# A change to a kernel

A Trainium2 kernel in raw Bass. Each change is traced through the code before it is run; then its result is given, and at the end why.

## The inputs

From the reference program:

~~~python
kernel_name = 'mk_flamingo_gated_d1_seqx_r4_d0d2cd'
~~~

The reference program's inputs, by name, type and shape:

~~~text
x: float32 [4, 512, 512]
ctx_512: float32 [4, 512, 128]
g_xattn: float32 [1]
g_ffn: float32 [1]
L0_xattn_W: float32 [1, 256]
L0_xattn_b: float32 [1]
L0_ffn_gate_w: float32 [16, 512]
L0_ffn_gate_up_packed: int32 [16, 64, 768]
L0_ffn_gate_up_scales: float32 [16, 4, 768]
L0_ffn_down_packed: int32 [16, 48, 512]
L0_ffn_down_scales: float32 [16, 3, 512]
L0_ffn_shared_gate_up_packed: int32 [64, 768]
L0_ffn_shared_gate_up_scales: float32 [4, 768]
L0_ffn_shared_down_packed: int32 [48, 512]
L0_ffn_shared_down_scales: float32 [3, 512]
~~~

## The kernel

This version passes the check below. Parts that the changes do not touch are left out, as marked.

~~~python
import math
from contextlib import ExitStack
import concourse.bass as bass
from concourse import mybir
F32, F16 = mybir.dt.float32, mybir.dt.float16
I32, U16 = mybir.dt.int32, mybir.dt.uint16
ALU = mybir.AluOpType
ACT = mybir.ActivationFunctionType
AX = mybir.AxisListType.X
P = 128
LN_EPS = 1e-5
P_ASEM = 0.6
TOP_K = 4
NIB = 8
NIB_HALF = NIB // 2
X_SCALE = 2.0 ** 4
W_SCALE = 2.0 ** 8
R_SCALE = 2.0 ** 6
CODE_SCALE = 2.0 ** 14
SPLITTER = 2.0 ** 15 + 1
def gated_xattn_moe(nc, x, ctx_512, g_xattn, g_ffn, xattn_w, xattn_b, gate_w, gu_packed, gu_scales,
                    dn_packed, dn_scales, sh_gu_packed, sh_gu_scales, sh_dn_packed, sh_dn_scales, out):
    B, S, H = x.shape
    D = ctx_512.shape[2]
    E = gu_packed.shape[0]
    GU = gu_packed.shape[2]
    I = GU // 2
    NT = B * S // P
    TB = S // P
    HC = H // P
    IC = I // P
    GR = H // NIB
    G_GU = gu_scales.shape[1]
    RG = P // NIB
    NE = E + 1
    T = B * S
    ROW = H + E
    KMAX = T // P
    SLOTS = T * TOP_K // P + E
    DUMP = T
# ... lines 41 to 44 left out
    gu_s_dram = nc.dram_tensor("gu_scale_halves", (2, NE, G_GU, GU), F16, kind="Internal").ap()
    rows_dram = nc.dram_tensor("token_rows", (T + P, ROW), F32, kind="Internal").ap()
    dn_s_dram = nc.dram_tensor("dn_scale_halves", (2, NE, IC, H), F16, kind="Internal").ap()
    with ExitStack() as ctx:
        def sb(name, shape, dt):
            return ctx.enter_context(nc.sbuf_tensor(name, shape, dt))
        def psum(name, shape, dt):
            return ctx.enter_context(nc.psum_tensor(name, shape, dt))
        def sem(name):
            return ctx.enter_context(nc.semaphore(name))
        X = sb("X", [P, NT, H], F32)
        xT = sb("xT", [P, NT, 2, HC, P], F16)
        wgu = sb("wgu", [P, 2, 2, HC, GU], F16)
        wdn = sb("wdn", [P, 2, 2, IC, H], F16)
        gu_raw = sb("gu_raw", [P, 2, GU], I32)
        dn_raw = sb("dn_raw", [P, 2, IC, H], I32)
        gu_sc = sb("gu_sc", [P, 2, 2, GU], F16)
        dn_sc = sb("dn_sc", [P, 2, 2, IC, H], F16)
        gu_half = sb("gu_half", [P, GU], U16)
        dq_sign = sb("dq_sign", [P, GU], U16)
        dq_mag = sb("dq_mag", [P, GU], U16)
        dq_code = sb("dq_code", [P, GU], F16)
        dn_bits = sb("dn_bits", [P, H], I32)
        dn_code = sb("dn_code", [P, H], F16)
        dn_shift = sb("dn_shift", [P, 1], I32)
# ... lines 70 to 113 left out
        tick = sb("tick", [P, 1], F32)
        pool_tick = sb("pool_tick", [P, 1], F32)
        cw = sb("cw", [P, NT, E], F32)
        shared_w = sb("shared_w", [P, 1], F32)
# ... lines 118 to 133 left out
        at = [2 * ROW]
        def in_room_b(shape, dt):
            n = math.prod(shape[1:])
            piece = room_b[:, at[0]:at[0] + n]
            at[0] += n
            assert at[0] <= B * S
            if dt != F32:
                piece = piece.bitcast(dt)
            return piece.rearrange("p (a b) -> p a b", a=shape[1]) if len(shape) == 3 else piece
# ... lines 143 to 160 left out
        tiles_f = sb("tiles_f", [P, E], F32)
# ... lines 162 to 165 left out
        parts_i = sb("parts_i", [P, E], I32)
        later_i = sb("later_i", [P, E], I32)
# ... lines 168 to 173 left out
        wslot = sb("wslot", [P, 2, E], F32)
# ... lines 175 to 192 left out
        ld_w = [sem("ld_w0"), sem("ld_w1")]
# ... lines 194 to 212 left out
        gwT_ready = sem("gwT_ready")
        lg_ps_ready = sem("lg_ps_ready")
        lgh_ready = sem("lgh_ready")
        lsub_ready = sem("lsub_ready")
        exp_ready = sem("exp_ready")
        half_ready = sem("half_ready")
        dq_ready = sem("dq_ready")
        gu_done = sem("gu_done")
        sg_done = sem("sg_done")
        act_done = sem("act_done")
        ah_done = sem("ah_done")
        al_done = sem("al_done")
        at_done = sem("at_done")
        aT_done = sem("aT_done")
        y_done = sem("y_done")
        acc_done = sem("acc_done")
        vs = sem("vector_step")
        dqs = sem("dequant_step")
        st_out = sem("st_out")
        st_rows = [sem("st_rows0"), sem("st_rows1")]
# ... lines 233 to 242 left out
        xTs_done = sem("xTs_done")
        wslot_done = sem("wslot_done")
        yev_done = sem("yev_done")
        added = sem("added")
# ... lines 247 to 249 left out
        def tile_order_h(ap):
            return ap.rearrange("p (c f r) -> p r f c", f=2, r=GR)
        def natural_h(ap):
            return ap.rearrange("p (r f c) -> p r f c", f=2, c=HC)
        def tile_order_i(ap):
            return ap.rearrange("p (t j r) -> p t r j", j=NIB, r=RG)
        def natural_i(ap):
            return ap.rearrange("p (t r j) -> p t r j", j=NIB, r=RG)
        def load_expert(sp, gp, dp, buf, n):
            for f in range(2):
                rows = slice(f * GR, (f + 1) * GR)
                sp.dma_start(gu_raw[rows, buf, :], gp).then_inc(ld_w[buf], 16)
                for hl in range(2):
                    for g in range(G_GU):
                        r0 = f * GR + g * RG
                        sp.dma_start(gu_sc[r0:r0 + RG, buf, hl, :],
                                     gu_s_dram[hl, n, g].unsqueeze(0).broadcast_to([RG, GU])).then_inc(ld_w[buf], 16)
            for j in range(NIB):
                sp.dma_start(dn_raw[j * RG:(j + 1) * RG, buf, :, :],
                             dp.rearrange("(t r) n -> r t n", r=RG)).then_inc(ld_w[buf], 16)
            for hl in range(2):
                sp.dma_start(dn_sc[:, buf, hl, :, :],
                             dn_s_dram[hl, n].unsqueeze(0).broadcast_to([P, IC, H])).then_inc(ld_w[buf], 16)
        LOADS = 2 * (1 + 2 * G_GU) + NIB + 2
        def loaded(n):
            return 16 * LOADS * (n // 2 + 1)
        POOL_CONST = 16
        SPLIT_STEPS = 10
        @block.sync
        def _(sp):
# ... lines 280 to 294 left out
            for hl in range(2):
                sp.dma_start(gu_s_dram[hl].rearrange("e g n -> (e g) n"), sc_h[:, hl, :]).then_inc(st_sc, 16)
                sp.dma_start(dn_s_dram[hl].rearrange("e g n -> (e g) n"), sd_h[:, hl, :]).then_inc(st_sc, 16)
            sp.wait_ge(st_sc, 64)
            load_expert(sp, sh_gu_packed, sh_dn_packed, 0, 0)
# ... lines 300 to 312 left out
            sp.dma_start(rows_dram[0:T, H:ROW].rearrange("(i p) e -> p i e", p=P), cw[:, :, :])\
                .then_inc(st_cw, 16)
            sp.wait_ge(dq_ready, 1)
            load_expert(sp, gu_packed[1], dn_packed[1], 0, 2)
            for b in range(B):
                sp.wait_ge(acc_done, (b + 1) * TB)
                sp.dma_start(out_t[b], X[:, b * TB:(b + 1) * TB, :]).then_inc(st_out, 16)
            sp.wait_ge(dq_ready, 2)
            load_expert(sp, gu_packed[2], dn_packed[2], 1, 3)
            with sp.Fori(1, E // 2 - 1) as h:
                sp.wait_ge(dq_ready, 2 * h + 1)
                load_expert(sp, gu_packed[2 * h + 1], dn_packed[2 * h + 1], 0, 2 * h + 2)
                sp.wait_ge(dq_ready, 2 * h + 2)
                load_expert(sp, gu_packed[2 * h + 2], dn_packed[2 * h + 2], 1, 2 * h + 3)
            sp.wait_ge(dq_ready, E - 1)
            load_expert(sp, gu_packed[E - 1], dn_packed[E - 1], 0, E)
            sp.wait_ge(st_out, 16 * (B + 1))
        @block.gpsimd
        def _(pool):
# ... lines 332 to 334 left out
            nc.gpsimd.memset(mhalf[:, :], -0.5).then_inc(pool_const, 1)
            nc.gpsimd.iota(dn_shift[:, :], [[0, 1]], base=P - 1, channel_multiplier=-1).then_inc(pool_const, 1)
            nc.gpsimd.memset(zeros[:, :], 0.0).then_inc(pool_const, 1)
            nc.gpsimd.memset(tri[:, :], 1.0).then_inc(pool_const, 1)
# ... lines 339 to 350 left out
            for n in range(2 * B):
                pool.wait_ge(ve_ready, n + 1)
                k = 0 if n < B else 1
                cols = slice((n % B) * TB, (n % B + 1) * TB)
                nc.gpsimd.tensor_tensor(rstd[:, k, cols], veps[:, k, cols], mhalf[:, cols], ALU.pow).then_inc(rstd_ready, 1)
            pool.wait_ge(rows_zero, 16)
            for b in range(2):
# ... lines 358 to 361 left out
            def hold_wait():
                nc.gpsimd.tensor_tensor(pool_tick[:, :], ones[:, 0:1], ones[:, 0:1], ALU.mult)
            def gather(s, b):
                col = pool.value_load(slot_i[0:1, 1, bass.ds(s, 1)], min_val=0, max_val=E * KMAX)
                if not isinstance(s, int) or s >= 2:
                    pool.wait_ge(tx_done, s - 1)
                    pool.wait_ge(wslot_done, s - 1)
                pool.wait_ge(route_ready, 1)
                nc.gpsimd.tensor_copy(idx_g[:, b:b + 1], tok[:, bass.ds(col, 1)]).then_inc(idx_g_ready, 1)
                pool.wait_ge(idx_g_ready, s + 1)
                hold_wait()
                nc.gpsimd.indirect_dma_start(xg[:, b, :], None, rows_dram[:, :],
                                             bass.IndirectOffsetOnAxis(idx_g[:, b:b + 1], 0)).then_inc(xg_ld[b], 16)
            def add(s, b):
                col = pool.value_load(slot_i[0:1, 1, bass.ds(s, 1)], min_val=0, max_val=E * KMAX)
                pool.wait_ge(yev_done, s + 1)
                if not isinstance(s, int) or s >= 1:
                    pool.wait_ge(added, 16 * s)
                pool.wait_ge(st_out, 16 * (B + 1))
                nc.gpsimd.tensor_copy(idx_s[:, b:b + 1], tok[:, bass.ds(col, 1)]).then_inc(idx_s_ready, 1)
                pool.wait_ge(idx_s_ready, s + 1)
                hold_wait()
                nc.gpsimd.indirect_dma_start(out[:, :], bass.IndirectOffsetOnAxis(idx_s[:, b:b + 1], 0), y_sb[:, b, :],
                                             None, compute_op=ALU.add).then_inc(added, 16)
            for s in range(4):
                gather(s, s % 2)
# ... lines 388 to 395 left out
        def _(a):
# ... lines 397 to 401 left out
            for hl in range(2):
                a.wait_ge(gwT_ps_ready, hl + 1)
                nc.scalar.activation(gwT[:, :, hl * E:(hl + 1) * E],
                                     tp_ps[hl][:, 0:HC * E // 2].bitcast(F16).rearrange("p (c e) -> p c e", e=E),
# ... lines 406 to 413 left out
            def split_x(i):
                a.wait_ge(xn_ready, i + 1)
                if i >= 2:
                    a.wait_ge(xT_ps_ready, i - 1)
                    a.wait_ge(st_rows[i % 2], 16 * (i // 2))
                nc.scalar.activation(tile_order_h(xhl[:, i % 2, 0, :]), natural_h(xn[:, i % 2, :]),
                                     ACT.Copy).then_inc(xh_ready, 1)
            def copy_xT(i):
                a.wait_ge(xT_ps_ready, i + 1)
                nc.scalar.activation(xT[:, i].rearrange("p a c t -> p (a c t)"), tp_ps[i % 2][:, :].bitcast(F16),
                                     ACT.Copy).then_inc(xT_ready, 1)
# ... lines 425 to 429 left out
            def route():
                a.wait_ge(lg_ps_ready, NT)
                nc.scalar.activation(lgh[:, :, :], lg_ps[:, :].rearrange("p (t k e) -> p t k e", k=2, e=E)[:, :, 1, :],
                                     ACT.Copy).then_inc(lgh_ready, 1)
                a.wait_ge(lsub_ready, 1)
                nc.scalar.activation(r_exp[:, :, :], lg[:, :, :], ACT.Exp).then_inc(exp_ready, 1)
            def activate(s, b):
                a.wait_ge(gu_done, s + 1)
                if not isinstance(s, int) or s >= 2:
                    a.wait_ge(act_done, s - 1)
                nc.scalar.activation(sg[:, b, :], g_ps[b][:, 0:I], ACT.Silu,
                                     scale=1.0 / (X_SCALE * W_SCALE)).then_inc(sg_done, 1)
                a.wait_ge(act_done, s + 1)
                if not isinstance(s, int) or s >= 2:
                    a.wait_ge(at_done, s - 1)
                nc.scalar.activation(tile_order_i(acth[:, b, 0, :]), natural_i(act[:, b, :]), ACT.Copy).then_inc(ah_done, 1)
            def copy_aT(s, b):
                a.wait_ge(at_done, s + 1)
                if not isinstance(s, int) or s >= 2:
                    a.wait_ge(y_done, s - 1)
                nc.scalar.activation(aT[:, b].rearrange("p a c t -> p (a c t)"), at_ps, ACT.Copy).then_inc(aT_done, 1)
            def take_rows(r, b):
                a.wait_ge(xg_ld[b], 8 * (r - b) + 16)
                if not isinstance(r, int) or r >= 2:
                    a.wait_ge(act_done, NT + r - 1)
                nc.scalar.activation(wslot[:, b, :], xg[:, b, H:ROW], ACT.Copy).then_inc(wslot_done, 1)
                a.wait_ge(tx_done, r + 1)
                if not isinstance(r, int) or r >= 2:
                    a.wait_ge(gu_done, NT + r - 1)
                nc.scalar.activation(xTs[:, b, :], xT_ps, ACT.Copy).then_inc(xTs_done, 1)
            def take_y(r, b):
                a.wait_ge(y_done, NT + r + 1)
                if not isinstance(r, int) or r >= 2:
                    a.wait_ge(added, 16 * (r - 1))
                nc.scalar.activation(y_sb[:, b, :], y_ps[b][:, :], ACT.Copy, scale=1.0 / W_SCALE).then_inc(yev_done, 1)
# ... lines 465 to 473 left out
            inner = a.value_load(pairs_i[0:1, 0:1], min_val=E // 2 - 2, max_val=SLOTS // 2 - 2)
            def slot(r, b, rows=True):
                copy_aT(r + (NT - 1), 1 - b)
                if rows:
                    take_rows(r + 1, 1 - b)
                activate(NT + r, b)
                if not isinstance(r, int) or r >= 1:
                    take_y(r - 1, 1 - b)
# ... lines 482 to 491 left out
        def _(v):
            count = [0]
            def step(ins, wait=True):
                count[0] += 1
                ins.then_inc(vs, 1)
                if wait:
                    v.wait_ge(vs, count[0])
            v.wait_ge(ld_sc, 64)
# ... lines 500 to 516 left out
            v.wait_ge(tg_ready, 1)
            step(nc.vector.tensor_scalar(tg[:, 2:3], tg[:, 0:1], P_ASEM, None, ALU.mult), wait=False)
            step(nc.vector.tensor_scalar(tg[:, 3:4], tg[:, 0:1], 1.0 - P_ASEM, None, ALU.mult))
            def norm_stats(st, agg, k, b):
                for i in range(b * TB, (b + 1) * TB):
                    step(nc.vector.bn_stats(st[:, i, :], X[:, i, :]))
                    step(nc.vector.bn_aggr(agg[:, i, :], st[:, i, :]))
                nc.vector.tensor_scalar(veps[:, k, b * TB:(b + 1) * TB], agg[:, b * TB:(b + 1) * TB, 1], LN_EPS, None,
                                        ALU.add).then_inc(ve_ready, 1)
            for b in range(B):
                v.wait_ge(ld_x[b], 16)
                norm_stats(stats, mv, 0, b)
            v.wait_ge(si_ps_ready, 1)
            nc.vector.tensor_scalar(si[:, :], si_ps[:, 0:NT], bias[:, 0:1], None, ALU.add).then_inc(si_ready, 1)
            v.wait_ge(rstd_ready, B)
            step(nc.vector.tensor_scalar(lnA[:, :], rstd[:, 0, :], tg[:, 3:4], None, ALU.mult))
            step(nc.vector.tensor_tensor(lnB[:, :], lnA[:, :], mv[:, :, 0], ALU.mult))
            step(nc.vector.tensor_scalar(lnB[:, :], lnB[:, :], -1.0, None, ALU.mult), wait=False)
            step(nc.vector.tensor_scalar(lnA[:, :], lnA[:, :], 1.0, None, ALU.add))
            for b in range(B):
                for i in range(b * TB, (b + 1) * TB):
# ... lines 538 to 540 left out
                    nc.vector.scalar_tensor_tensor(X[:, i, :], sig[:, i % 2, :], tg[:, 2:3], xmix[:, i % 2, :],
                                                   ALU.mult, ALU.add).then_inc(x1_ready, 1)
                    v.wait_ge(x1_ready, i + 1)
                norm_stats(stats2, mv2, 1, b)
# ... lines 545 to 556 left out
            def route():
# ... lines 558 to 561 left out
                for i in range(NT):
                    step(nc.vector.max(top8[:, i, :], lg[:, i, :]), wait=(i == NT - 1))
                kth = top8[:, :, TOP_K - 1:TOP_K].broadcast_to([P, NT, E])
                step(nc.vector.tensor_tensor(r_gt[:, :, :], lg[:, :, :], kth, ALU.is_gt), wait=False)
                step(nc.vector.tensor_tensor(r_eq[:, :, :], lg[:, :, :], kth, ALU.is_equal))
                nc.vector.tensor_tensor(lg[:, :, :], lg[:, :, :], top8[:, :, 0:1].broadcast_to([P, NT, E]),
                                        ALU.subtract).then_inc(lsub_ready, 1)
                step(nc.vector.tensor_reduce(r_need[:, :], r_gt[:, :, :], AX, ALU.add), wait=False)
                step(nc.vector.memset(r_keep[:, :, :], 1.0))
                step(nc.vector.memset(r_keep[:, :, 0:1], 0.0))
# ... lines 572 to 587 left out
            def ranks():
# ... lines 589 to 594 left out
                step(nc.vector.tensor_tensor(ranki.rearrange("p (e i) -> p e i", i=NT), rank,
                                             rt_ps[:, 0:NT * E].rearrange("p (i e) -> p e i", e=E), ALU.add))
                step(nc.vector.tensor_scalar(rankm, ranki, 7, None, ALU.logical_shift_right))
                step(nc.vector.tensor_copy(rank_k[:, :], rankm))
                step(nc.vector.tensor_scalar(ranki, ranki, P - 1, None, ALU.bitwise_and))
                step(nc.vector.scalar_tensor_tensor(rank_q[:, :, :], ranki.rearrange("p (e i) -> p e i", i=NT), 1.0,
                                                    r_gt[:, :, :].rearrange("p i e -> p e i"), ALU.add, ALU.mult))
                cells = values.rearrange("p (g k) -> p g k", k=KMAX)
                step(nc.vector.tensor_tensor(cells, rank_k[:, :].unsqueeze(2).broadcast_to([P, E * NT, KMAX]),
# ... lines 604 to 607 left out
            def tables():
                step(nc.vector.tensor_scalar(tiles_i[:, :], r_run[:, :, NT - 1], float(P - 1), None, ALU.add))
                step(nc.vector.tensor_scalar(tiles_i[:, :], tiles_i[:, :], 7, None, ALU.logical_shift_right))
                step(nc.vector.tensor_scalar(tiles_f[:, :], tiles_i[:, :], 1.0, None, ALU.max))
                step(nc.vector.tensor_tensor_scan(cum_f[:, :], ones[:, 0:E], tiles_f[:, :], 0.0, ALU.mult, ALU.add))
                step(nc.vector.tensor_copy(odd_i[:, :], cum_f[:, E - 1:E]))
                step(nc.vector.tensor_scalar(odd_i[:, :], odd_i[:, :], 1, None, ALU.bitwise_and))
                step(nc.vector.tensor_copy(odd_f[:, :], odd_i[:, :]))
                for t in (tiles_f, cum_f):
                    step(nc.vector.tensor_tensor(t[:, E - 1:E], t[:, E - 1:E], odd_f[:, :], ALU.add))
                step(nc.vector.tensor_copy(tiles_i[:, :], tiles_f[:, :]), wait=False)
                step(nc.vector.tensor_tensor(first_i[:, :], cum_f[:, :], tiles_f[:, :], ALU.subtract), wait=False)
                step(nc.vector.tensor_scalar(pairs_i[:, :], cum_f[:, E - 1:E], 0.5, -2.0, ALU.mult, ALU.add), wait=False)
                step(nc.vector.tensor_scalar(parts_i[:, :], tiles_f[:, :], float(PARTS), -1.0, ALU.min, ALU.mult))
                step(nc.vector.tensor_scalar(later_i[:, :], parts_i[:, :], -1.0, -1.0, ALU.mult, ALU.add), wait=False)
                step(nc.vector.tensor_scalar(parts_i[:, :], parts_i[:, :], float(PARTS + 1), None, ALU.add))
                by_expert = [P, SLOTS, E]
                step(nc.vector.tensor_tensor(slot_ge, iota_s[:, :].unsqueeze(2).broadcast_to(by_expert),
                                             cum_f[:, :].unsqueeze(1).broadcast_to(by_expert), ALU.is_ge))
                step(nc.vector.tensor_tensor(slot_nt, slot_ge, tiles_f[:, :].unsqueeze(1).broadcast_to(by_expert), ALU.mult))
                for k, t in enumerate((slot_ge, slot_nt)):
                    step(nc.vector.tensor_reduce(slot_f[:, k, :], t, AX, ALU.add))
                step(nc.vector.tensor_copy(slot_i[:, 0, :], slot_f[:, 0, :]), wait=False)
                step(nc.vector.scalar_tensor_tensor(slot_f[:, 1, :], slot_f[:, 0, :], float(KMAX), slot_f[:, 1, :],
                                                    ALU.mult, ALU.subtract))
                step(nc.vector.tensor_tensor(slot_i[:, 1, :], slot_f[:, 1, :], iota_s[:, :], ALU.add))
            def mark_places(e):
                if e >= 2:
                    v.wait_ge(list_ready, e - 1)
                nc.vector.tensor_tensor(onehot[:, e % 2], rank_q[:, e, :].unsqueeze(2).broadcast_to([P, NT, P]),
                                        iota_q[:, :].unsqueeze(1).broadcast_to([P, NT, P]),
                                        ALU.is_equal).then_inc(onehot_ready, 1)
            def lists():
                v.wait_ge(list_ready, E)
                ps = rt_ps[:, 0:E * KMAX]
                step(nc.vector.tensor_scalar(tok0, ps, 0.0, None, ALU.is_equal))
                step(nc.vector.scalar_tensor_tensor(tokf, tok0, dump_row[:, 0:1], ps, ALU.mult, ALU.add))
                step(nc.vector.tensor_scalar(tok[:, 0:E * KMAX], tokf, -1.0, None, ALU.add))
                step(nc.vector.tensor_scalar(tok[:, E * KMAX:], dump_row[:, :], -1.0, None, ALU.add))
                nc.vector.memset(tick[:, 0:1], 0.0).then_inc(route_ready, 1)
            PARTS = HC
            COLS = IC * H // PARTS
            STEPS = 12
            N_STEPS = 2 + PARTS * STEPS
            def dequant(n, buf, k):
                done = n * N_STEPS + 2 + k * STEPS
                c = HC - 1 - k
                at = [0]
                def link(ins, wait=True):
                    at[0] += 1
                    ins.then_inc(dqs, 1)
                    if wait:
                        v.wait_ge(dqs, done + at[0])
                cols = slice(k * COLS, (k + 1) * COLS) if isinstance(k, int) else bass.ds(k * COLS, COLS)
                raw = dn_raw[:, buf].rearrange("p t n -> p (t n)")[:, cols]
                v.wait_ge(dqs, done)
                link(nc.vector.tensor_scalar(dq_sign[:, :], gu_half[:, :], 0x8000, None, ALU.bitwise_and), wait=False)
                link(nc.vector.tensor_scalar(dq_mag[:, :], gu_half[:, :], 3, 0x0E00, ALU.logical_shift_right,
                                             ALU.bitwise_and), wait=False)
                link(nc.vector.tensor_scalar(dn_bits[:, 0:COLS], raw, dn_shift[:, 0:1], None,
                                             ALU.logical_shift_left))
                link(nc.vector.tensor_tensor(dq_mag[:, :], dq_mag[:, :], dq_sign[:, :], ALU.bitwise_or), wait=False)
                link(nc.vector.tensor_scalar(dn_bits[:, 0:COLS], dn_bits[:, 0:COLS], 3, 0x8E000000 - (1 << 32),
                                             ALU.arith_shift_right, ALU.bitwise_and))
                link(nc.vector.tensor_scalar(dq_code[:, :], dq_mag[:, :].bitcast(F16), CODE_SCALE, None, ALU.mult),
                     wait=False)
                link(nc.vector.tensor_scalar(dn_code[:, 0:COLS],
                                             dn_bits[:, 0:COLS].bitcast(F16).rearrange("p (n f) -> p n f", f=2)[:, :, 1],
                                             CODE_SCALE, None, ALU.mult))
                link(nc.vector.tensor_scalar(gu_half[:, :], gu_half[:, :], 4, None, ALU.logical_shift_left), wait=False)
                for hl in range(2):
                    link(nc.vector.tensor_tensor(wgu[:, buf, hl, c, :], dq_code[:, :], gu_sc[:, buf, hl, :], ALU.mult),
                         wait=False)
                for hl in range(2):
                    link(nc.vector.tensor_tensor(wdn[:, buf, hl].rearrange("p t n -> p (t n)")[:, cols],
                                                 dn_code[:, 0:COLS],
                                                 dn_sc[:, buf, hl].rearrange("p t n -> p (t n)")[:, cols], ALU.mult),
                         wait=False)
                assert at[0] == STEPS
            def start_dequant(n, buf):
                if not isinstance(n, int) or n:
                    v.wait_ge(dqs, n * N_STEPS)
                v.wait_ge(ld_w[buf], loaded(n))
                words = gu_raw[:, buf, :].bitcast(U16).rearrange("p (n f) -> p n f", f=2)
                for f in range(2):
                    rows = slice(f * GR, (f + 1) * GR)
                    nc.vector.tensor_copy(gu_half[rows, :], words[rows, :, f]).then_inc(dqs, 1)
            def end_dequant(n):
                v.wait_ge(dqs, (n + 1) * N_STEPS)
                nc.vector.memset(tick[:, 0:1], 0.0).then_inc(dq_ready, 1)
            start_dequant(0, 0)
            for k in range(PARTS):
                dequant(0, 0, k)
            end_dequant(0)
            def slot(s, b, weight, y_tile=None):
                if not isinstance(s, int) or s >= 2:
                    v.wait_ge(at_done, s - 1)
                v.wait_ge(sg_done, s + 1)
                if y_tile is None:
                    v.wait_ge(wslot_done, s + 1 - NT)
                nc.vector.scalar_tensor_tensor(act[:, b, :], gu_ps[:, 2 + b, 0:I], weight, sg[:, b, :], ALU.mult,
                                               ALU.mult).then_inc(act_done, 1)
                v.wait_ge(ah_done, s + 1)
                nc.vector.tensor_tensor(tile_order_i(acth[:, b, 1, :]), natural_i(act[:, b, :]),
                                        tile_order_i(acth[:, b, 0, :]), ALU.subtract).then_inc(al_done, 1)
            def add_y(i):
                v.wait_ge(y_done, i + 1)
                nc.vector.scalar_tensor_tensor(X[:, i, :], y_ps[i % 2][:, :], 1.0 / W_SCALE, X[:, i, :], ALU.mult,
                                               ALU.add).then_inc(acc_done, 1)
            def part_1(k):
                if k == 0:
                    v.wait_ge(list_ready, E)
                    start_dequant(1, 1)
                dequant(1, 1, k)
            work = {0: [route], 2: [ranks, tables], NT - 4: [lists]}
            for e in range(E):
                work.setdefault(3 + e // 2, []).append(lambda e=e: mark_places(e))
            for k in range(PARTS):
                work.setdefault(NT - PARTS + k, []).append(lambda k=k: part_1(k))
            for i in range(NT):
                slot(i, i % 2, shared_w[:, 0:1], y_tile=i)
                if i:
                    add_y(i - 1)
                for w in work.get(i, []):
                    w()
            end_dequant(1)
            def routed_slot(r, e):
                b = r % 2
                slot(r + NT, b, wslot[:, b, bass.ds(e, 1)])
            def expert(e, buf_next, add_last=False):
                at_e = bass.ds(e, 1)
                first = v.value_load(first_i[0:1, at_e], min_val=0, max_val=SLOTS)
                tiles = v.value_load(tiles_i[0:1, at_e], min_val=1, max_val=KMAX + 1)
                n = e + 2
                routed_slot(first, e)
                if add_last:
                    add_y(NT - 1)
                if buf_next is None:
                    with v.If(tiles > 1):
                        with v.Fori(1, tiles) as k:
                            routed_slot(first + k, e)
                    return
                parts = v.value_load(parts_i[0:1, at_e], min_val=1, max_val=PARTS)
                v.wait_ge(y_done, first + NT)
                start_dequant(n, buf_next)
                with v.Fori(0, parts) as k:
                    dequant(n, buf_next, k)
                later = v.value_load(later_i[0:1, at_e], min_val=0, max_val=PARTS - 1)
                with v.If(later > 0):
                    with v.Fori(0, later) as k:
                        routed_slot(first + k + 1, e)
                        dequant(n, buf_next, nc.s_assert_within(parts + k, 1, PARTS - 1,
                                                                   skip_runtime_bounds_check_because='later = PARTS - parts'))
                end_dequant(n)
                with v.If(tiles > PARTS):
                    with v.Fori(PARTS, tiles) as k:
                        routed_slot(first + k, e)
            v.wait_ge(route_ready, 1)
            expert(0, 0, add_last=True)
            expert(1, 1)
            with v.Fori(1, E // 2 - 1) as h:
                expert(2 * h, 0)
                expert(2 * h + 1, 1)
            expert(E - 2, 0)
            expert(E - 1, None)
        @block.tensor
        def _(pe):
# ... lines 775 to 799 left out
            def transpose_x(i):
                pe.wait_ge(xl_ready, i + 1)
                if i >= 2:
                    pe.wait_ge(xT_ready, i - 1)
                dst = tp_ps[i % 2][:, :].bitcast(F16)
                for k in range(2 * HC):
                    mm = nc.tensor.transpose(dst[:, k * P:(k + 1) * P], xhl[:, i % 2].rearrange("p a h -> p (a h)")[:, k * P:(k + 1) * P],
                                             id16[:, :])
                mm.then_inc(xT_ps_ready, 1)
            def route(i):
                pe.wait_ge(xT_ready, i + 1)
                for k in range(2 * HC):
                    mm = nc.tensor.matmul(lg_ps[:, i * 2 * E:(i + 1) * 2 * E], xT[:, i, k // HC, k % HC, :], gwT[:, k % HC, :],
                                          start=(k == 0), stop=(k == 2 * HC - 1))
                mm.then_inc(lg_ps_ready, 1)
# ... lines 815 to 819 left out
            def gate_up(s, b, x, w, half):
                if half == 0 and (not isinstance(s, int) or s >= 2):
                    pe.wait_ge(act_done, s - 1)
                for c in range(half * HC // 2, (half + 1) * HC // 2):
                    for xp, wp in ((0, 0), (0, 1), (1, 0)):
                        for ps, col in ((g_ps, 0), (u_ps, I)):
                            mm = nc.tensor.matmul(ps[b][:, 0:I], x(xp * HC + c), wgu[:, w, wp, c, col:col + I],
                                                  start=(c == 0 and xp == 0 and wp == 0),
                                                  stop=(c == HC - 1 and xp == 1), skip_group_check=True)
                if half == 1:
                    mm.then_inc(gu_done, 1)
            def transpose_act(s, b):
                pe.wait_ge(ah_done, s + 1)
                pe.wait_ge(al_done, s + 1)
                if not isinstance(s, int) or s >= 1:
                    pe.wait_ge(aT_done, s)
                for hl in range(2):
                    for t in range(IC):
                        k = hl * IC + t
                        mm = nc.tensor.transpose(at_ps[:, k * P:(k + 1) * P], acth[:, b, hl, t * P:(t + 1) * P], id16[:, :])
                mm.then_inc(at_done, 1)
            def down(s, b, w, routed):
                pe.wait_ge(aT_done, s + 1)
                if isinstance(s, int) and 2 <= s < NT + 2:
                    pe.wait_ge(acc_done, s - 1)
                elif not isinstance(s, int) or s >= 2:
                    pe.wait_ge(yev_done, s - 1 - NT)
                n = 0
                for t in range(IC):
                    for ap, wp in ((0, 0), (0, 1), (1, 0)):
                        mm = nc.tensor.matmul(y_ps[b][:, :], aT[:, b, ap, t, :], wdn[:, w, wp, t, :],
                                              start=(n == 0), stop=(n == 3 * IC - 1))
                        n += 1
                mm.then_inc(y_done, 1)
            def transpose_rows(r, b):
                pe.wait_ge(xg_ld[b], 8 * (r - b) + 16)
                if not isinstance(r, int) or r >= 1:
                    pe.wait_ge(xTs_done, r)
                halves = xg[:, b, 0:H].bitcast(F16)
                for k in range(2 * HC):
                    mm = nc.tensor.transpose(xT_ps[:, k * P:(k + 1) * P], halves[:, k * P:(k + 1) * P], id16[:, :])
                mm.then_inc(tx_done, 1)
            def count():
                pe.wait_ge(sel_ready, 1)
                nc.tensor.matmul(rt_ps[:, 0:NT * E], tri[:, :], sel16[:, :], start=True, stop=True)
                nc.tensor.matmul(rt_ps[:, NT * E:2 * NT * E], ones16[:, :], sel16[:, :], start=True,
                                 stop=True).then_inc(count_ready, 1)
            def list_tokens(e):
                pe.wait_ge(onehot_ready, e + 1)
                cells = values.rearrange("p (e i k) -> p e i k", i=NT, k=KMAX)
                for i in range(NT):
                    mm = nc.tensor.matmul(rt_ps[:, e * KMAX:(e + 1) * KMAX], onehot[:, e % 2, i, :], cells[:, e, i, :],
                                          start=(i == 0), stop=(i == NT - 1))
                mm.then_inc(list_ready, 1)
            pe.wait_ge(dq_ready, 1)
            for i in range(NT):
                def x(k, i=i):
                    return xT[:, i, k // HC, k % HC, :]
                b = i % 2
                gate_up(i, b, x, 0, 0)
                if i:
# ... lines 881 to 884 left out
                    list_tokens(2 * (i - 4))
                    list_tokens(2 * (i - 4) + 1)
                if i == NT - 1:
                    pe.wait_ge(route_ready, 1)
                    transpose_rows(0, 0)
                gate_up(i, b, x, 0, 1)
                if i:
                    down(i - 1, 1 - b, 0, False)
            inner = pe.value_load(pairs_i[0:1, 0:1], min_val=E // 2 - 2, max_val=SLOTS // 2 - 2)
            def slot(r, b, rows=True):
                s = NT + r
                e = pe.value_load(slot_i[0:1, 0, bass.ds(r, 1)], min_val=0, max_val=E - 1)
                w = (e + 1) % 2
                def x(k):
                    return xTs[:, b, k * P:(k + 1) * P]
                pe.wait_ge(dq_ready, e + 2)
                pe.wait_ge(xTs_done, r + 1)
                gate_up(s, b, x, w, 0)
                transpose_act(s - 1, 1 - b)
                if rows:
                    transpose_rows(r + 1, 1 - b)
                gate_up(s, b, x, w, 1)
                if isinstance(r, int) and r == 0:
                    w_prev = 0
                else:
                    e_prev = pe.value_load(slot_i[0:1, 0, bass.ds(r - 1, 1)], min_val=0, max_val=E - 1)
                    w_prev = (e_prev + 1) % 2
                down(s - 1, 1 - b, w_prev, True)
            slot(0, 0)
            slot(1, 1)
            with pe.Fori(1, inner + 1) as j:
                slot(2 * j, 0)
                slot(2 * j + 1, 1)
            slot(2 * inner + 2, 0)
            slot(2 * inner + 3, 1, rows=False)
            transpose_act(2 * inner + 3 + NT, 1)
            e_last = pe.value_load(slot_i[0:1, 0, bass.ds(2 * inner + 3, 1)], min_val=0, max_val=E - 1)
            down(2 * inner + 3 + NT, 1, (e_last + 1) % 2, True)
_NAMES = ["x", "ctx_512", "g_xattn", "g_ffn", "L0_xattn_W", "L0_xattn_b", "L0_ffn_gate_w", "L0_ffn_gate_up_packed",
          "L0_ffn_gate_up_scales", "L0_ffn_down_packed", "L0_ffn_down_scales", "L0_ffn_shared_gate_up_packed",
          "L0_ffn_shared_gate_up_scales", "L0_ffn_shared_down_packed", "L0_ffn_shared_down_scales"]
def kernel(**inputs):
    import numpy as np
    import concourse.bacc as bacc
    from concourse.bass_utils import run_bass_kernel_spmd
    nc = bacc.Bacc("TRN2", target_bir_lowering=False, num_devices=1)
    arrays, args = {}, []
    for name in _NAMES:
        a = np.ascontiguousarray(inputs[name])
        arrays[f"in_{name}"] = a
        args.append(nc.dram_tensor(f"in_{name}", a.shape, mybir.dt.from_np(a.dtype), kind="ExternalInput").ap())
    b, n, h = inputs["x"].shape
    out = nc.dram_tensor("out", (b * n + P, h), F32, kind="ExternalOutput").ap()
# ... lines 938 to 941 left out
~~~

## The check

Each version is built for the chip and then run in the instruction-level simulator with its race detector on. The run must end, and the outputs must be finite and agree with the reference within bounds. A version can fail by a data race, a semaphore race, a deadlock, NaN or inf, wrong values, a read of memory that it has not written, or a refusal by the build. The simulator fills memory that was never written with NaN and refuses most reads of bytes that still belong to an earlier tile. The race detector takes semaphore waits and drains, with what follows from them, as order. Queue order serves between TensorE's matmuls and transposes, except in the row-tile case below; on another engine it does not order a compute instruction's write after an earlier compute instruction's read, whatever the distance. It also counts as data races, when nothing orders them, two engines on one PSUM bank and 32-partition quadrant, reads included; two matmuls from different row tiles of one tiling mode into one bank and quadrant; and two Pool instructions in which different Q7 cores both read or both write the same 16 partitions, the cores being counted from each operand's start partition. A wait on an engine's compute instruction covers its earlier compute instructions. Most reads of SBUF or PSUM bytes last written under another tensor's name are refused, padding included.

## Change 1, to the kernel above

~~~diff
--- before.py
+++ after.py
@@ -216,6 +216,7 @@
         lsub_ready = sem("lsub_ready")
         exp_ready = sem("exp_ready")
         half_ready = sem("half_ready")
+        dqg_ready = sem("dqg_ready")
         dq_ready = sem("dq_ready")
         gu_done = sem("gu_done")
         sg_done = sem("sg_done")
@@ -258,7 +259,8 @@
         def load_expert(sp, gp, dp, buf, n):
             for f in range(2):
                 rows = slice(f * GR, (f + 1) * GR)
-                sp.dma_start(gu_raw[rows, buf, :], gp).then_inc(ld_w[buf], 16)
+                sp.dma_start(gu_raw[rows, buf, :].bitcast(U16)[:, 0:2 * GU - f], gp.bitcast(U16)[:, f:])\
+                    .then_inc(ld_w[buf], 16)
                 for hl in range(2):
                     for g in range(G_GU):
                         r0 = f * GR + g * RG
@@ -618,9 +620,9 @@
                 step(nc.vector.tensor_copy(tiles_i[:, :], tiles_f[:, :]), wait=False)
                 step(nc.vector.tensor_tensor(first_i[:, :], cum_f[:, :], tiles_f[:, :], ALU.subtract), wait=False)
                 step(nc.vector.tensor_scalar(pairs_i[:, :], cum_f[:, E - 1:E], 0.5, -2.0, ALU.mult, ALU.add), wait=False)
-                step(nc.vector.tensor_scalar(parts_i[:, :], tiles_f[:, :], float(PARTS), -1.0, ALU.min, ALU.mult))
+                step(nc.vector.tensor_scalar(parts_i[:, :], tiles_f[:, :], float(PARTS - 1), -1.0, ALU.min, ALU.mult))
                 step(nc.vector.tensor_scalar(later_i[:, :], parts_i[:, :], -1.0, -1.0, ALU.mult, ALU.add), wait=False)
-                step(nc.vector.tensor_scalar(parts_i[:, :], parts_i[:, :], float(PARTS + 1), None, ALU.add))
+                step(nc.vector.tensor_scalar(parts_i[:, :], parts_i[:, :], float(PARTS), None, ALU.add))
                 by_expert = [P, SLOTS, E]
                 step(nc.vector.tensor_tensor(slot_ge, iota_s[:, :].unsqueeze(2).broadcast_to(by_expert),
                                              cum_f[:, :].unsqueeze(1).broadcast_to(by_expert), ALU.is_ge))
@@ -647,66 +649,88 @@
                 nc.vector.memset(tick[:, 0:1], 0.0).then_inc(route_ready, 1)
             PARTS = HC
             COLS = IC * H // PARTS
-            STEPS = 12
-            N_STEPS = 2 + PARTS * STEPS
-            def dequant(n, buf, k):
-                done = n * N_STEPS + 2 + k * STEPS
-                c = HC - 1 - k
+            G_STEPS, D_STEPS = 7, 5
+            N_STEPS = 1 + PARTS * (G_STEPS + D_STEPS)
+            def dequant(n, buf, g, d, fill=None, free=None):
+                if d is None:
+                    done = n * N_STEPS + 1
+                elif g is None:
+                    done = (n + 1) * N_STEPS - D_STEPS
+                else:
+                    done = n * N_STEPS + 1 + G_STEPS + d * (G_STEPS + D_STEPS)
                 at = [0]
                 def link(ins, wait=True):
                     at[0] += 1
                     ins.then_inc(dqs, 1)
                     if wait:
                         v.wait_ge(dqs, done + at[0])
-                cols = slice(k * COLS, (k + 1) * COLS) if isinstance(k, int) else bass.ds(k * COLS, COLS)
-                raw = dn_raw[:, buf].rearrange("p t n -> p (t n)")[:, cols]
                 v.wait_ge(dqs, done)
-                link(nc.vector.tensor_scalar(dq_sign[:, :], gu_half[:, :], 0x8000, None, ALU.bitwise_and), wait=False)
-                link(nc.vector.tensor_scalar(dq_mag[:, :], gu_half[:, :], 3, 0x0E00, ALU.logical_shift_right,
-                                             ALU.bitwise_and), wait=False)
-                link(nc.vector.tensor_scalar(dn_bits[:, 0:COLS], raw, dn_shift[:, 0:1], None,
-                                             ALU.logical_shift_left))
-                link(nc.vector.tensor_tensor(dq_mag[:, :], dq_mag[:, :], dq_sign[:, :], ALU.bitwise_or), wait=False)
-                link(nc.vector.tensor_scalar(dn_bits[:, 0:COLS], dn_bits[:, 0:COLS], 3, 0x8E000000 - (1 << 32),
-                                             ALU.arith_shift_right, ALU.bitwise_and))
-                link(nc.vector.tensor_scalar(dq_code[:, :], dq_mag[:, :].bitcast(F16), CODE_SCALE, None, ALU.mult),
-                     wait=False)
-                link(nc.vector.tensor_scalar(dn_code[:, 0:COLS],
-                                             dn_bits[:, 0:COLS].bitcast(F16).rearrange("p (n f) -> p n f", f=2)[:, :, 1],
-                                             CODE_SCALE, None, ALU.mult))
-                link(nc.vector.tensor_scalar(gu_half[:, :], gu_half[:, :], 4, None, ALU.logical_shift_left), wait=False)
-                for hl in range(2):
-                    link(nc.vector.tensor_tensor(wgu[:, buf, hl, c, :], dq_code[:, :], gu_sc[:, buf, hl, :], ALU.mult),
-                         wait=False)
-                for hl in range(2):
-                    link(nc.vector.tensor_tensor(wdn[:, buf, hl].rearrange("p t n -> p (t n)")[:, cols],
-                                                 dn_code[:, 0:COLS],
-                                                 dn_sc[:, buf, hl].rearrange("p t n -> p (t n)")[:, cols], ALU.mult),
-                         wait=False)
-                assert at[0] == STEPS
+                if g is not None:
+                    c = HC - 1 - g
+                    link(nc.vector.tensor_scalar(dq_sign[:, :], gu_half[:, :], 0x8000, None, ALU.bitwise_and), wait=False)
+                    link(nc.vector.tensor_scalar(dq_mag[:, :], gu_half[:, :], 3, 0x0E00, ALU.logical_shift_right,
+                                                 ALU.bitwise_and), wait=d is None)
+                if d is not None:
+                    cols = slice(d * COLS, (d + 1) * COLS) if isinstance(d, int) else bass.ds(d * COLS, COLS)
+                    raw = dn_raw[:, buf].rearrange("p t n -> p (t n)")[:, cols]
+                    link(nc.vector.tensor_scalar(dn_bits[:, 0:COLS], raw, dn_shift[:, 0:1], None,
+                                                 ALU.logical_shift_left))
+                if g is not None:
+                    link(nc.vector.tensor_tensor(dq_mag[:, :], dq_mag[:, :], dq_sign[:, :], ALU.bitwise_or),
+                         wait=d is None)
+                if fill:
+                    fill()
+                if d is not None:
+                    link(nc.vector.tensor_scalar(dn_bits[:, 0:COLS], dn_bits[:, 0:COLS], 3, 0x8E000000 - (1 << 32),
+                                                 ALU.arith_shift_right, ALU.bitwise_and), wait=g is None)
+                if g is not None:
+                    link(nc.vector.tensor_scalar(dq_code[:, :], dq_mag[:, :].bitcast(F16), CODE_SCALE, None, ALU.mult))
+                if d is not None:
+                    link(nc.vector.tensor_scalar(dn_code[:, 0:COLS],
+                                                 dn_bits[:, 0:COLS].bitcast(F16).rearrange("p (n f) -> p n f", f=2)[:, :, 1],
+                                                 CODE_SCALE, None, ALU.mult), wait=g is None)
+                if g is not None:
+                    link(nc.vector.tensor_scalar(gu_half[:, :], gu_half[:, :], 4, None, ALU.logical_shift_left), wait=False)
+                    for hl in range(2):
+                        link(nc.vector.tensor_tensor(wgu[:, buf, hl, c, :], dq_code[:, :], gu_sc[:, buf, hl, :], ALU.mult),
+                             wait=False)
+                if d is not None:
+                    if g is not None:
+                        v.wait_ge(dqs, done + at[0] - 2)
+                    if free is not None:
+                        v.wait_ge(y_done, free)
+                    for hl in range(2):
+                        link(nc.vector.tensor_tensor(wdn[:, buf, hl].rearrange("p t n -> p (t n)")[:, cols],
+                                                     dn_code[:, 0:COLS],
+                                                     dn_sc[:, buf, hl].rearrange("p t n -> p (t n)")[:, cols], ALU.mult),
+                             wait=False)
+                assert at[0] == (g is not None) * G_STEPS + (d is not None) * D_STEPS
             def start_dequant(n, buf):
                 if not isinstance(n, int) or n:
                     v.wait_ge(dqs, n * N_STEPS)
                 v.wait_ge(ld_w[buf], loaded(n))
                 words = gu_raw[:, buf, :].bitcast(U16).rearrange("p (n f) -> p n f", f=2)
-                for f in range(2):
-                    rows = slice(f * GR, (f + 1) * GR)
-                    nc.vector.tensor_copy(gu_half[rows, :], words[rows, :, f]).then_inc(dqs, 1)
+                nc.vector.tensor_copy(gu_half[:, :], words[:, :, 0]).then_inc(dqs, 1)
+                dequant(n, buf, 0, None)
+            def end_gate_up(n):
+                v.wait_ge(dqs, (n + 1) * N_STEPS - D_STEPS)
+                nc.vector.memset(tick[:, 0:1], 0.0).then_inc(dqg_ready, 1)
             def end_dequant(n):
                 v.wait_ge(dqs, (n + 1) * N_STEPS)
                 nc.vector.memset(tick[:, 0:1], 0.0).then_inc(dq_ready, 1)
             start_dequant(0, 0)
-            for k in range(PARTS):
-                dequant(0, 0, k)
+            for k in range(1, PARTS):
+                dequant(0, 0, k, k - 1)
+            end_gate_up(0)
+            dequant(0, 0, None, PARTS - 1)
             end_dequant(0)
-            def slot(s, b, weight, y_tile=None):
+            def activations(s, b, weight):
                 if not isinstance(s, int) or s >= 2:
                     v.wait_ge(at_done, s - 1)
                 v.wait_ge(sg_done, s + 1)
-                if y_tile is None:
-                    v.wait_ge(wslot_done, s + 1 - NT)
                 nc.vector.scalar_tensor_tensor(act[:, b, :], gu_ps[:, 2 + b, 0:I], weight, sg[:, b, :], ALU.mult,
                                                ALU.mult).then_inc(act_done, 1)
+            def low_halves(s, b):
                 v.wait_ge(ah_done, s + 1)
                 nc.vector.tensor_tensor(tile_order_i(acth[:, b, 1, :]), natural_i(act[:, b, :]),
                                         tile_order_i(acth[:, b, 0, :]), ALU.subtract).then_inc(al_done, 1)
@@ -714,54 +738,73 @@
                 v.wait_ge(y_done, i + 1)
                 nc.vector.scalar_tensor_tensor(X[:, i, :], y_ps[i % 2][:, :], 1.0 / W_SCALE, X[:, i, :], ALU.mult,
                                                ALU.add).then_inc(acc_done, 1)
-            def part_1(k):
+            def first_weights(k):
                 if k == 0:
                     v.wait_ge(list_ready, E)
                     start_dequant(1, 1)
-                dequant(1, 1, k)
+                if k < PARTS - 1:
+                    dequant(1, 1, k + 1, k)
+                    return
+                end_gate_up(1)
+                dequant(1, 1, None, k)
+                end_dequant(1)
+                start_dequant(2, 0)
             work = {0: [route], 2: [ranks, tables], NT - 4: [lists]}
             for e in range(E):
                 work.setdefault(3 + e // 2, []).append(lambda e=e: mark_places(e))
             for k in range(PARTS):
-                work.setdefault(NT - PARTS + k, []).append(lambda k=k: part_1(k))
+                work.setdefault(NT - PARTS + k, []).append(lambda k=k: first_weights(k))
             for i in range(NT):
-                slot(i, i % 2, shared_w[:, 0:1], y_tile=i)
+                activations(i, i % 2, shared_w[:, 0:1])
+                low_halves(i, i % 2)
                 if i:
                     add_y(i - 1)
                 for w in work.get(i, []):
                     w()
-            end_dequant(1)
+            def head(r, e):
+                b = r % 2
+                v.wait_ge(wslot_done, r + 1)
+                activations(r + NT, b, wslot[:, b, bass.ds(e, 1)])
             def routed_slot(r, e):
-                b = r % 2
-                slot(r + NT, b, wslot[:, b, bass.ds(e, 1)])
+                head(r, e)
+                low_halves(r + NT, r % 2)
             def expert(e, buf_next, add_last=False):
                 at_e = bass.ds(e, 1)
                 first = v.value_load(first_i[0:1, at_e], min_val=0, max_val=SLOTS)
                 tiles = v.value_load(tiles_i[0:1, at_e], min_val=1, max_val=KMAX + 1)
                 n = e + 2
-                routed_slot(first, e)
-                if add_last:
-                    add_y(NT - 1)
                 if buf_next is None:
+                    routed_slot(first, e)
                     with v.If(tiles > 1):
                         with v.Fori(1, tiles) as k:
                             routed_slot(first + k, e)
                     return
-                parts = v.value_load(parts_i[0:1, at_e], min_val=1, max_val=PARTS)
-                v.wait_ge(y_done, first + NT)
-                start_dequant(n, buf_next)
-                with v.Fori(0, parts) as k:
-                    dequant(n, buf_next, k)
-                later = v.value_load(later_i[0:1, at_e], min_val=0, max_val=PARTS - 1)
+                parts = v.value_load(parts_i[0:1, at_e], min_val=1, max_val=PARTS - 1)
+                later = v.value_load(later_i[0:1, at_e], min_val=0, max_val=PARTS - 2)
+                head(first, e)
+                dequant(n, buf_next, 1, 0, fill=lambda: low_halves(first + NT, first % 2), free=first + NT)
+                if add_last:
+                    add_y(NT - 1)
+                with v.If(parts > 1):
+                    with v.Fori(1, parts) as k:
+                        dequant(n, buf_next, k + 1, k)
                 with v.If(later > 0):
                     with v.Fori(0, later) as k:
-                        routed_slot(first + k + 1, e)
-                        dequant(n, buf_next, nc.s_assert_within(parts + k, 1, PARTS - 1,
-                                                                   skip_runtime_bounds_check_because='later = PARTS - parts'))
+                        s = first + k + 1
+                        part = nc.s_assert_within(parts + k, 1, PARTS - 2,
+                                                  skip_runtime_bounds_check_because="later = PARTS - 1 - parts")
+                        head(s, e)
+                        dequant(n, buf_next, part + 1, part, fill=lambda: low_halves(s + NT, s % 2))
+                end_gate_up(n)
+                with v.If(tiles > PARTS - 1):
+                    routed_slot(first + PARTS - 1, e)
+                dequant(n, buf_next, None, PARTS - 1)
                 end_dequant(n)
                 with v.If(tiles > PARTS):
                     with v.Fori(PARTS, tiles) as k:
                         routed_slot(first + k, e)
+                if not isinstance(e, int) or e < E - 2:
+                    start_dequant(n + 1, 1 - buf_next)
             v.wait_ge(route_ready, 1)
             expert(0, 0, add_last=True)
             expert(1, 1)
@@ -871,7 +914,7 @@
                     mm = nc.tensor.matmul(rt_ps[:, e * KMAX:(e + 1) * KMAX], onehot[:, e % 2, i, :], cells[:, e, i, :],
                                           start=(i == 0), stop=(i == NT - 1))
                 mm.then_inc(list_ready, 1)
-            pe.wait_ge(dq_ready, 1)
+            pe.wait_ge(dqg_ready, 1)
             for i in range(NT):
                 def x(k, i=i):
                     return xT[:, i, k // HC, k % HC, :]
@@ -888,6 +931,8 @@
                     pe.wait_ge(route_ready, 1)
                     transpose_rows(0, 0)
                 gate_up(i, b, x, 0, 1)
+                if i == 1:
+                    pe.wait_ge(dq_ready, 1)
                 if i:
                     down(i - 1, 1 - b, 0, False)
             inner = pe.value_load(pairs_i[0:1, 0:1], min_val=E // 2 - 2, max_val=SLOTS // 2 - 2)
@@ -897,7 +942,7 @@
                 w = (e + 1) % 2
                 def x(k):
                     return xTs[:, b, k * P:(k + 1) * P]
-                pe.wait_ge(dq_ready, e + 2)
+                pe.wait_ge(dqg_ready, e + 2)
                 pe.wait_ge(xTs_done, r + 1)
                 gate_up(s, b, x, w, 0)
                 transpose_act(s - 1, 1 - b)
@@ -909,6 +954,7 @@
                 else:
                     e_prev = pe.value_load(slot_i[0:1, 0, bass.ds(r - 1, 1)], min_val=0, max_val=E - 1)
                     w_prev = (e_prev + 1) % 2
+                    pe.wait_ge(dq_ready, e_prev + 2)
                 down(s - 1, 1 - b, w_prev, True)
             slot(0, 0)
             slot(1, 1)
~~~

### Trace

1. Hunks in order.
 - New semaphore `dqg_ready`.
 - `load_expert`: the `gu_raw` DMA goes through U16, and for f=1 starts one half-word later in the source.
 - `tables`: `parts_i` uses PARTS-1 and PARTS.
 - `dequant(n, buf, g, d, fill, free)` is split into gate-up (7 steps) and down (5 steps); buffers are gu_half, dq_sign, dq_mag, dq_code, dn_bits, dn_code, wgu, wdn; semaphore dqs.
 - `start_dequant` makes one copy plus gate-up part 0; `end_gate_up` is new.
 - `slot` becomes `activations`, `low_halves` and `head`; `part_1` becomes `first_weights`; `expert` is reordered.
 - PE waits on `dqg_ready` for gate_up and on `dq_ready` for down.

2. Load. GR = H/8 and 2·GR covers the 128 partitions, so H=512, HC=PARTS=4. For f=1 the source `[:, 1:]` has 2·GU-1 half-words and the destination `[:, 0:2 * GU - f]` has as many. Destination half-word 2n holds source half-word 2n+1, the high half. Is the unwritten last half-word of those rows read? `words[:, :, 0]` reads indices 0, 2, ..., 2·GU-2; index 2·GU-1 is never touched. Both sides are U16, so there is no cast on the SP queue. The DMA count per load is unchanged, so `loaded(n)` holds.

3. Step counts. N_STEPS = 1 + 4·12 = 49. For n=0: the copy makes dqs 1; `dequant(0,0,0,None)` has done=1 and adds 7, giving 8. `(1,0)` has done = 0+1+7+0 = 8 and ends at 20; `(2,1)` starts at 20, `(3,2)` at 32 and ends at 44. `end_gate_up` waits for 49-5 = 44. `(None,3)` starts at 44 and ends at 49. `end_dequant` waits for 49. The gate-up links number seven and the down links five, so the assert holds.

4. Waits inside a combined call, g=1, d=0, done=8, first met in the static `dequant(0, 0, k, k - 1)` with k=1.
 - Link 1 writes dq_sign and link 2 dq_mag (`wait=d is None` is False). Link 3 writes dn_bits and waits for 11, covering 1 to 3.
 - Link 4, `tensor_tensor(dq_mag, dq_mag, dq_sign, bitwise_or)`, has `wait=d is None`: False.
 - `fill` is None here.
 - Link 5, the arithmetic shift of dn_bits, has `wait=g is None`: False, since g=1.
 - Link 6 is `tensor_scalar(dq_code, dq_mag.bitcast(F16), CODE_SCALE, ...)`. It reads all of dq_mag, which link 4 wrote.

 Is there any wait between link 4's increment (dqs=12) and link 6? The last wait before link 6 is `dqs >= 11` after link 3. Nothing there asks for 12. In the old code link 5 kept its default wait, to done+5, which covered the or; that wait is the one removed. The Trainium skill's VectorE page says the per-op DRAIN does not make a same-engine read-after-write safe. It adds that an intervening op was measured to remove the stale read on silicon, and link 5 is one. The check's detector, however, takes semaphore waits and drains as order, and a VectorE queue position is neither. The read of dq_mag is therefore unordered with its write.

5. Does the dynamic form with `fill` supply the order? `low_halves` does `v.wait_ge(ah_done, s + 1)`. ScalarE raises ah_done after waiting on act_done, and act_done comes from the activation issued in `head`, before links 1 to 4. That wait says nothing of link 4. The expert loops have the same gap.

6. The other links of that call. Link 6 waits for done+6, covering link 5 before link 7 reads dn_bits, and covering dq_code before wgu. Link 8 overwrites gu_half after links 1 and 2, which were waited on. Before wdn, `v.wait_ge(dqs, done + at[0] - 2)` asks for done+8, covering dn_code at link 7. In the g-only form link 4 waits, and in the d-only form link 5 waits. The gap is in the combined form alone.

7. wgu reuse. `start_dequant(2, 0)` runs at tile NT-1, after `activations(NT-1)` waited on sg_done=NT, hence gu_done=NT: the shared expert's gate_up reads are finished. At the end of `expert(e)` the buffer `1 - buf_next` is expert e's own; for e=0 it is buffer 1, and w=(0+1)%2=1. Every tile of e has passed `head`, which follows its gu_done. These writes are ordered.

8. wdn reuse. The first write in `expert` waits for `y_done >= first + NT`, which is the down of slot first-1, the old buffer's last user. Can that wait hang with `low_halves` moved into the fill? PE's slot `first` runs `transpose_act(s-1)`, gate_up and `down(s-1)`, and needs only the previous slot's al_done and `dq_ready >= e_prev + 2`, already given. For first=0, down(NT-1) needs acc_done NT-2, while add_y has reached NT-1. No cycle.

9. Parts and tiles. With tiles=1, parts=4-1=3 and later=0; tiles=2 gives 2 and 1; tiles≥3 gives 1 and 2. Down parts 0..2 are covered, the last by `(None, 3)`. Slots are first, the `later` ones, first+3 when tiles>3, and the rest from 4. `part` is at most 2 = PARTS-2. All tiles are processed once.

10. PE waits. gate_up of expert e waits for dqg_ready e+2, that is n=e+1. down waits for dq_ready e_prev+2. The final down has no such wait, but its transpose waits on al_done of the last slot, which VectorE issues after `end_dequant(E)` waited for all dqs steps. Closed. The tick memsets of `end_gate_up` and `end_dequant` are separated by later waits on dqs, which cover the earlier ones.

11. Loads. n=2 is issued after dq_ready 1 and n=3 after dq_ready 2 and the output store, whose acc_done=NT comes from `add_y(NT-1)` before `expert(0)` calls `start_dequant(3, 1)`. No deadlock.

12. Weighing. Buffer hand-over, counts and tile coverage hold. The one fault is the unwaited dq_mag read of step 4: no wait lies on that path, so it is met on every schedule and already in the shared expert's first combined part. An in-order simulator would give right values there, so the detector is what should object. The doubt left is whether it forgives a read one instruction behind its write. Forecast: a data race on dq_mag.

Verdict before the run: it fails with a data race (chance of passing: 14 in 100).

### Result

The version failed with a data race.

~~~text
RaceCondition: Single-core race (core 0)
READ(dq_mag) without proper synchronization with prior op WRITE(dq_mag) which is DVE instruction #172, but this READ is only synchronized with DVE instructions through #171.
Prior Instruction I-1757 : DVE TensorTensor wait:S[dequant_step]>=11 out=[dt.uint16@dq_mag_set:[[768, 128], [1, 768]]] in=[dt.uint16@dq_mag_set:[[768, 128], [1, 768]], dt.uint16@dq_sign_set:[[768, 128], [1, 768]]] op=AluOpType.bitwise_or  update:S[dequant_step]++1
Current Instruction I-1759 : DVE TensorScalarPtr out=[dt.float16@dq_code_set:[[768, 128], [1, 768]]] in=[dt.float16@dq_mag_set:[[768, 128], [1, 768]], 16384] op0=AluOpType.mult reverse0=False op1=AluOpType.bypass reverse1=False apply_transpose=False is_tensor_scalar_addr=False is_scalar_tensor_tensor=False is_tensor_tensor_scan=False negate_second_output=False  update:S[dequant_step]++1
~~~

## Trying a fix

Step 4 found it: I-1757 is link 4, the `bitwise_or` writing `dq_mag` as DVE #172, and I-1759 is link 6. Order reaches only #171, link 3, by `dequant_step>=11`; `wait=g is None` on link 5 removed the covering wait. Restoring it serves every combined call.

~~~diff
--- before.py
+++ after.py
@@ -683,5 +683,5 @@
                 if d is not None:
                     link(nc.vector.tensor_scalar(dn_bits[:, 0:COLS], dn_bits[:, 0:COLS], 3, 0x8E000000 - (1 << 32),
-                                                 ALU.arith_shift_right, ALU.bitwise_and), wait=g is None)
+                                                 ALU.arith_shift_right, ALU.bitwise_and))
                 if g is not None:
                     link(nc.vector.tensor_scalar(dq_code[:, :], dq_mag[:, :].bitcast(F16), CODE_SCALE, None, ALU.mult))
~~~

Link 5 again waits for `done + 5`, which covers link 4's write before link 6 reads `dq_mag`; the down-only form is unchanged. The awaited increments come from earlier instructions of the same queue, so no deadlock arises, and the step count stays 12. The remaining risk is a fault hidden later, in the dynamic expert loops or the buffer hand-overs. Recounting those waits shows none, so a pass is likely. Chance of passing: 85 in 100.

The patched version passed the check.

The run confirms that link 5's restored wait orders the `dq_mag` read in every combined call that it met; the patched version was not run on a chip. The patch cures the fault. It gives up issuing link 6 before link 5 completes, but its wait comes after `fill`, so no wait for the or stands before `low_halves`. A wait for `done + 4` before link 6 would also serve, though no run tested it.

## Why change 1 failed

The deciding rule comes from the check and the message: the detector takes semaphore waits and drains as order, and VectorE queue position does not order this read after its write.

Harm on a chip is unclear. The Trainium skill says the DRAIN does not make a same-engine read-after-write safe, but also that one intervening DVE op removed the stale reads it measured; link 5 is such an op. This pair was not run on a chip.

The trace in hindsight. Step 4 decided it, and step 3's count (8 at the start of the first combined part) agrees with it.

False in step 12: "a read one instruction behind its write". The read is two behind, link 4 to link 6, with the `dn_bits` shift between, as step 4 itself has it.

The result settles step 12's doubt whether the detector forgives that distance: it does not. Step 12's "An in-order simulator would give right values there" is a guess that the failing run does not test.

Step 8's "needs only" is too narrow: the printed PE `slot` also waits on `dqg_ready`, `xTs_done` and `act_done`, among others, and its `down` on `aT_done`.

To carry over. When a chain of links on one engine other than TensorE is split into optional halves with conditional waits, go through each combination of halves and find, for every read of what an earlier link wrote and every write over what one read or wrote, a wait or a drain that covers the earlier link, directly or through a later instruction of that engine. A wait that sat on a neighbouring link may have been the only cover.
